# A change to a kernel

A Trainium2 kernel in raw Bass. Each change is traced through the code before it is run; then its result is given, and at the end why.

## The inputs

From the reference program:

~~~python
kernel_name = 'mk_metaformer_d1_conv_nhwc512_7bcb44'
~~~

The reference program's inputs, by name, type and shape:

~~~text
x: float32 [64, 14, 14, 512]
L0_conv_Wu: float32 [512, 1024]
L0_conv_bu: float32 [1024]
L0_conv_Wv: float32 [512, 1024]
L0_conv_bv: float32 [1024]
L0_conv_Wo: float32 [1024, 512]
L0_conv_bo: float32 [512]
L0_conv_rpe_pos_w: float32 [2, 512]
L0_conv_rpe_pos_b: float32 [512]
L0_conv_rpe_w1: float32 [512, 512]
L0_conv_rpe_b1: float32 [512]
L0_conv_rpe_w2: float32 [512, 512]
L0_conv_rpe_b2: float32 [512]
L0_conv_rpe_w3: float32 [512, 512]
L0_conv_rpe_b3: float32 [512]
L0_conv_rpe_out_w: float32 [512, 1024]
L0_conv_rpe_out_b: float32 [1024]
L0_ffn_fc1_w: float32 [2048, 512]
L0_ffn_fc1_b: float32 [2048]
L0_ffn_fc2_w: float32 [256, 2048]
L0_ffn_fc2_b: float32 [256]
~~~

## The kernel

This version passes the check below. Parts that the changes do not touch are left out, as marked.

~~~python
from contextlib import ExitStack
import numpy as np
import concourse.bass as bass
from concourse import mybir
F32 = mybir.dt.float32
F32R = mybir.dt.float32r
U32 = mybir.dt.uint32
ALU = mybir.AluOpType
ACT = mybir.ActivationFunctionType
P = 128
IMAGES, SIDE = 64, 14
POS = SIDE * SIDE
HALF = POS // 2
ROWS_HALF = SIDE // 2
TOKENS = IMAGES * POS
TILES = TOKENS // P
E = 512
EC = E // P
D = 1024
DC = D // P
HID = 2048
HC = HID // P
LL = E // 2
# ... lines 24 to 32 left out
FIRST_PIECES = (0, 20, 40, 58, IMAGES)
MORE_PIECES = tuple(range(0, IMAGES + 1, IMAGES // V_PIECES))
TROWS = ROWS_HALF + SIDE
GT = 4
GROUPS = -(-TILES // GT)
# ... lines 38 to 43 stand in the diff
    PIECE = 2048
    W1_BANKS = LC * HID // 512
    with ExitStack() as ctx:
        sb = lambda n, s, t=F32: ctx.enter_context(nc.sbuf_tensor(n, s, t))
        sem = lambda n: ctx.enter_context(nc.semaphore(n))
        pos = sb("pos", [3, W_REL])
        pos_w = sb("pos_w", [3, E])
        bias = sb("mlp_bias", [1, L - 1, E])
        gamma = sb("gamma", [P, OT])
        bout = sb("bout", [P, D])
        w = [[sb(f"mlp_w{p}{i}", [P, EC, E], F32R) for p in ("hi", "lo")] for i in range(2)]
        wout = env.wv
        H = [[sb(f"mlp_h{p}{i}", [P, EC, OT * P], F32R) for p in ("hi", "lo")] for i in range(2)]
        relu_sq = sb("mlp_relu_sq", [P, 2, 2, W_REL])
        relu, sq = relu_sq[:, 0], relu_sq[:, 1]
        T = sb("mlp_T", [P, OT * P])
# ... lines 60 to 64 left out
        banks = [ctx.enter_context(nc.psum_tensor(f"mlp_ps{i}", [P, 512], F32)) for i in range(8)]
        pos_loaded, bias_loaded, small_loaded, ones_set = (sem(n) for n in ("pos_loaded", "bias_loaded", "small_loaded", "ones_set"))
        w_hi, w_lo = sem("mlp_w_hi"), sem("mlp_w_lo")
        prod, relu_ready, squared, added, lo_ready, summed, rooted = (
# ... lines 69 to 75 left out
        rows = lambda name: d[name].rearrange("(k p) n -> p k n", p=P)
# ... lines 77 to 81 left out
        stage = [env.shared[:, i * PIECE:(i + 1) * PIECE].rearrange("p (k n) -> p k n", k=src.shape[1])
                 for i, (src, _, _) in enumerate(pieces)]
        SPLIT_AT = {(0, 1): 0, (1, 1): 1, (2, 0): 2, (2, 1): 3, (2, 3): 4}
# ... lines 85 to 89 left out
        def _(sp):
# ... lines 91 to 93 left out
            for i in range(len(pieces)):
                sp.dma_start(stage[i], pieces[i][0]).then_inc(staged[i], 16)
# ... lines 96 to 99 left out
            sp.dma_start(bout[:], bass.AP(b.tensor, 0, [[0, P], [1, D]])).then_inc(small_loaded, 16)
            sp.dma_start(interp[:], d["half_interpT"].rearrange("(k p) n -> p k n", p=P)).then_inc(small_loaded, 16)
            sp.dma_start(fc1[1], rows("fc1_wT")[:, 1, :]).then_inc(fc1_loaded[1], 16)
# ... lines 103 to 109 stand in the diff
            for t in range(OT):
                sp.wait_ge(a_ready, 2 * (t + 1))
                n = min(P, NREL - t * P)
                dst = bass.AP(env.a_dram.tensor, t * P * CC, [[CC, n], [NREL * CC, CHUNKS], [1, CC]])
                sp.dma_start(dst, env.a_tile[0:n, t, :].rearrange("p (k c) -> p k c", c=CC)).then_inc(env.a_stored, 16)
            for k in range(2, EC):
                sp.wait_ge(fc1_used, k - 1)
                sp.dma_start(fc1[k % 2], rows("fc1_wT")[:, k, :]).then_inc(fc1_loaded[k % 2], 16)
# ... lines 118 to 122 left out
        def _(pe):
            def three(out, a, b, first, last):
                for i, (p, q) in enumerate(((0, 0), (0, 1), (1, 0))):
                    mm = nc.tensor.matmul(out, a[p], b[q], start=(first and i == 0), stop=(last and i == 2))
# ... lines 127 to 163 left out
            for t in range(OT):
                for n in range(2):
# ... lines 166 to 170 left out
                    for k in range(EC):
                        if t == 0 and n == 0:
                            pe.wait_ge(lo_ready, EC * (L - 1) + k + 1)
                        mm = three(banks[2 * (t % 3) + n][:], [p[:, k, t * P:(t + 1) * P] for p in H[(L - 1) % 2]],
                                   [p[:, k, n * 512:(n + 1) * 512] for p in wout], k == 0, k == EC - 1)
                    mm.then_inc(a_prod, 1)
                if t == 0:
                    pe.wait_ge(added, EC * L)
                    pe.wait_ge(rooted, 2 * (L - 1))
                    for i in range(OT):
                        mm = nc.tensor.matmul(banks[6][:, i:i + 1], T[:, i * P:(i + 1) * P], ones[:], start=True, stop=True)
# ... lines 182 to 185 left out
            for k in range(EC):
                pe.wait_ge(fc1_loaded[k % 2], 16 * (k // 2 + 1))
                for r in range(LC):
                    if fed[k, r]:
                        for n in range(HID // 512):
                            mm = nc.tensor.matmul(banks[HID // 512 * r + n][:], interp[:, k, r * P:(r + 1) * P], fc1[k % 2][:, n * 512:(n + 1) * 512],
# ... lines 192 to 245 left out
        def _(dve):
# ... lines 247 to 270 left out
            for t in range(OT):
                dve.wait_ge(gb_ready, t + 1)
                for n in range(2):
                    dve.wait_ge(a_prod, 2 * t + n + 1)
                    a = env.a_tile[:, t, n * 512:(n + 1) * 512]
                    nc.vector.scalar_tensor_tensor(out=a, in0=banks[2 * (t % 3) + n][:], scalar=coef[:, t:t + 1],
                                                   in1=a, op0=ALU.mult, op1=ALU.add).then_inc(a_ready, 1)
# ... lines 278 to 282 left out
def values(nc, d, env):
    with ExitStack() as ctx:
        sb = lambda n, s, t=F32: ctx.enter_context(nc.sbuf_tensor(n, s, t))
        sem = lambda n: ctx.enter_context(nc.semaphore(n))
        (wvh, wvl), ident = env.wv, env.ident
        bvb = sb("bvb", [P, D])
        minus_half = sb("minus_halfA", [P, 1])
        step_in = sb("step_inA", [P, 1])
        x, x_loaded = env.xA, env.xA_loaded
# ... lines 292 to 297 stand in the diff
        var = [sb(f"varA{i}", [P, 1]) for i in range(2)]
        rstd = [sb(f"rstdA{i}", [P, 1]) for i in range(2)]
        psT = [ctx.enter_context(nc.psum_tensor(f"psTA{i}", [P, E], F32)) for i in range(2)]
        psV = [[ctx.enter_context(nc.psum_tensor(f"psVA{i}{n}", [P, 512], F32)) for n in range(2)] for i in range(2)]
        b_loaded, const_set = sem("bv_loaded"), sem("constA")
        WU_AFTER = 4
        WU_PARTS = EC
        wu_stage = env.x.rearrange("p i c -> p (i c)").rearrange("p (k n) -> p k n", n=D)
        wu_staged, wu_hi, wu_lo = sem("wu_staged"), sem("wu_hi_done"), sem("wu_lo_done")
        v_stored = [sem(f"vA_stored{i}") for i in range(2)]
# ... lines 308 to 319 stand in the diff
        def more_pairs(eng, step, lo, hi):
            with eng.Fori(lo, hi) as j:
                for s in range(2):
                    step(j, s, False)
        @block.sync
# ... lines 325 to 335 stand in the diff
            def first_wu(half):
                if half:
                    sp.wait_ge(wu_lo, WU_PARTS // 2)
                src = d["L0_conv_Wu"].rearrange("(k p) n -> p k n", p=P)[:, half * EC // 2:(half + 1) * EC // 2, :]
                sp.dma_start(wu_stage, src).then_inc(wu_staged, 16)
            def first_x():
                sp.wait_ge(wu_lo, WU_PARTS)
                sp.dma_start(in_pairs(env.x, GT), token_pairs(d["x"], 0, GT)).then_inc(env.x_loaded, 16)
            sp.wait_ge(env.a_stored, 16 * OT)
            sp.wait_ge(env.w1_stored, 16 * LC * HID // 512)
            done = 1
            for i in range(2):
# ... lines 348 to 354 left out
                done = at + WU_AFTER
# ... lines 356 to 362 left out
        def _(pool):
# ... lines 364 to 371 left out
            done = 1
            for i in range(WU_PARTS):
                upto = before_pair(2 * i // WU_PARTS) + WU_AFTER + 1 + 2 * (i % (WU_PARTS // 2))
                more_pairs(pool, root, done, upto)
                done = upto
# ... lines 377 to 384 left out
                done = upto + 1
            more_pairs(pool, root, done, PAIRS)
        @block.vector
        def _(dve):
            def norm(j, s, first):
                t = 2 * j + s
                dve.wait_ge(x_loaded[s], 16 * (j + 1) if not first else 16)
                nc.vector.bn_stats(stat[s][:], x[s][:]).then_inc(chain, 1)
                dve.wait_ge(chain, t + 1)
                nc.vector.memset(step_in[:], 0.0)
                nc.vector.bn_aggr(mv[s][:], stat[s][:]).then_inc(mean_ready, 1)
                dve.wait_ge(mean_ready, t + 1)
                nc.vector.tensor_scalar(var[s][:], mv[s][:, 1:2], LN1_EPS, None, ALU.add).then_inc(var_ready, 1)
                dve.wait_ge(rstd_ready, t + 1)
                if not first:
                    dve.wait_ge(turned, t - 1)
                nc.vector.tensor_scalar(xn[s][:], x[s][:], mv[s][:, 0:1], rstd[s][:], ALU.subtract, ALU.mult).then_inc(normed, 1)
            def low(j, s, first):
                t = 2 * j + s
                dve.wait_ge(hi_ready, t + 1)
                if not first:
                    dve.wait_ge(v_prod, t - 1)
                nc.vector.tensor_tensor(xtl[s][:], psT[s][:], xth[s][:].bitcast(F32), ALU.subtract).then_inc(lo_ready, 1)
            def bias(j, s, first):
                t = 2 * j + s
                dve.wait_ge(v_prod, t + 1)
                if not first:
                    dve.wait_ge(v_stored[s], 16 * j)
                for n in range(2):
                    c = slice(n * 512, (n + 1) * 512)
                    nc.vector.tensor_tensor(v[s][:, c], psV[s][n][:], bvb[:, c], ALU.add).then_inc(v_pre, 1)
            norm(0, 0, True)
            norm(0, 1, True)
            low(0, 0, True)
# ... lines 419 to 426 left out
            with dve.Fori(1, PAIRS - 1) as j:
                for s in range(2):
                    norm(j + 1, s, False)
                    bias(j, s, False)
                    low(j + 1, s, False)
            for s in range(2):
                bias(PAIRS - 1, s, False)
        @block.tensor
        def _(pe):
            def turn(j, s, first):
                t = 2 * j + s
# ... lines 438 to 443 stand in the diff
            def project(j, s, first):
                t = 2 * j + s
                pe.wait_ge(lo_ready, t + 1)
                if not first:
                    pe.wait_ge(v_pre, 2 * (t - 1))
                parts = [(xth[s], wvh), (xth[s], wvl), (xtl[s], wvh)]
                for n in range(2):
                    for k in range(EC):
                        for i, (a, b) in enumerate(parts):
                            mm = nc.tensor.matmul(psV[s][n][:], a[:, k * P:(k + 1) * P], b[:, k, n * 512:(n + 1) * 512],
                                                  start=(k == 0 and i == 0), stop=(k == EC - 1 and i == 2))
                mm.then_inc(v_prod, 1)
# ... lines 456 to 461 left out
            with pe.Fori(1, PAIRS - 1) as j:
                for s in range(2):
                    project(j, s, False)
                    turn(j + 1, s, False)
            for s in range(2):
                project(PAIRS - 1, s, False)
        @block.scalar
        def _(act):
            def high(j, s, first):
                t = 2 * j + s
                act.wait_ge(turned, t + 1)
# ... lines 473 to 494 stand in the diff
        src = env.v_dram.rearrange("(b q) c -> q b c", q=POS)[
            kh * HALF:(kh + 1) * HALF, b0:b1, bass.ds((2 * j + s) * VC, VC)]
        sp.dma_start(env.v[s][:, kh, b0:b1, :], src).then_inc(env.v_loaded[s], 16)
def load_T(sp, nc, env, n, par):
    for p in range(ROWS_HALF):
        src = env.a_rows[bass.ds(n, 1), p]
        sp.dma_start(env.T[par][p * SIDE:(p + 1) * SIDE].rearrange("q (r s) c -> q r (s c)", r=TROWS),
                     src.rearrange("o q r f -> (o q) r f")).then_inc(env.T_loaded[par], 16)
# ... lines 503 to 506 left out
def convolve(nc, d, env):
# ... lines 508 to 512 left out
    with ExitStack() as ctx:
        sb = lambda n, s, t=F32: ctx.enter_context(nc.sbuf_tensor(n, s, t))
        sem = lambda n: ctx.enter_context(nc.semaphore(n))
# ... lines 516 to 562 left out
        def _(pe):
            def chunk(j, s, tt, first):
# ... lines 565 to 569 left out
                for h in range(2):
                    for qq in range(BANKS):
# ... lines 572 to 574 left out
                        for q in (2 * qq, 2 * qq + 1):
                            for kh in range(2):
                                c = h * HQ + q
                                mm = nc.tensor.matmul(bank[h * IMAGES:(h + 1) * IMAGES, (q % 2) * POS:(q % 2 + 1) * POS],
# ... lines 579 to 611 left out
        def _(act):
            evacuate(act, nc.scalar.copy, out_act, 1)
def groups(nc, d, env):
# ... lines 615 to 621 stand in the diff
        sem = lambda n: ctx.enter_context(nc.semaphore(n))
        ident, x, x_loaded = env.ident, env.x, env.x_loaded
        bu, b1 = sb("bu", [P, DC]), sb("b1", [P, HC])
# ... lines 625 to 631 stand in the diff
        u = sb("u", [P, 2, G])
        zh, zl = sb("zh", [P, 2, G], F32R), sb("zl", [P, 2, G], F32R)
        llh, lll = sb("llh", [P, LC, GP], F32R), sb("lll", [P, LC, GP], F32R)
# ... lines 635 to 652 stand in the diff
        ll_prod, llh_ready, lll_ready = sem("ll_prod"), sem("llh_ready"), sem("lll_ready")
        h_prod, h_act, hl_ready, h_used = sem("h_prod"), sem("h_act"), sem("hl_ready"), sem("h_used")
# ... lines 655 to 663 left out
        for src, (hi, lo) in ((d["L0_conv_Wo"], env.wo), (env.w1_dram, env.w1), (d["fc2_wT"], env.w2)):
            src = src.rearrange("(k p) n -> p k n", p=P)
# ... lines 666 to 669 left out
        def stage(i):
            k = pieces[i][0].shape[1]
            return (x1, r)[i % 2].rearrange("p i c -> p (i c)").rearrange("p (k n) -> p k n", k=k)
        def tiles(g):
            return max(0, min(GT, TILES - GT * g)) if g >= 0 else 0
# ... lines 675 to 684 left out
        def _(sp):
            def load_constants():
                for t, name in ((bu, "bu"), (b1, "b1")):
                    sp.dma_start(t[:], d[name]).then_inc(const_loaded, 16)
                for t, name, n in ((bo, "L0_conv_bo", E), (b2, "L0_ffn_fc2_b", LL)):
                    sp.dma_start(t[:], bass.AP(d[name].tensor, 0, [[0, P], [1, n]])).then_inc(const_loaded, 16)
            def load_x(g, nt):
# ... lines 692 to 697 stand in the diff
                    for m in range(YR):
                        load_y(0, m, GT)
                if i >= 2:
                    sp.wait_ge(w_lo, i - 1)
                sp.dma_start(stage(i), src).then_inc(staged[i % 2], 16)
# ... lines 703 to 710 stand in the diff
                        load_y(g, m, cur)
                if nxt:
                    sp.wait_ge(bo_added, GT * g + cur)
                    load_x(g + 1, nxt)
                    for m in range(YR):
                        sp.wait_ge(z_made, halves(g, cur, m + YR + 1))
                        load_y(g + 1, m, nxt)
            iterations(sp, step)
            sp.wait_ge(out_stored, 16 * GROUPS)
        @block.gpsimd
# ... lines 721 to 738 stand in the diff
                    second_root(g - 1, prev)
                for i in range(GT):
                    if cur and i % 2 and i < prev:
# ... lines 742 to 769 stand in the diff
                return mm
            def step(g, cur, prev, last, nxt, age):
                n, pairs = cur * P, prev * P // 2
                def make_u(m):
                    if m == 0:
                        pe.wait_ge(xtl_ready, GT * g + cur)
                    if m >= 2:
                        pe.wait_ge(u_ready, DC * g + m - 1)
                    elif age >= 2:
                        pe.wait_ge(h_act, 2 * HC * (g - 1))
                    for k in range(EC):
                        c = slice(m * P, (m + 1) * P)
                        mm = three(work[m % 2][:, 0:n], [w[:, k, c] for w in env.wu], [t[:, k, 0:n] for t in (xth, xtl)],
                                   k == 0, k == EC - 1)
                    mm.then_inc(u_prod, 1)
                def make_ll():
                    pe.wait_ge(s4_ready, GT // 2 * (g - 1) + prev // 2)
                    if age >= 2:
                        pe.wait_ge(lln_ready, g - 1)
                    for t in range(prev // 2):
                        for c in range(LC):
                            mm = nc.tensor.transpose(ffn[1][:, c * GP + t * P:c * GP + (t + 1) * P],
                                                     s4[:, t, c * P:(c + 1) * P], ident[:])
                    mm.then_inc(ll_prod, 1)
                def use_z(q):
                    if age == 0 and q == 0:
                        pe.wait_ge(w_lo, WO)
# ... lines 797 to 802 stand in the diff
                            mm.then_inc(acc_ready, 1)
                        elif i == cur - 1:
                            mm.then_inc(wo_used, 1)
                def make_h(m):
                    if age == 1 and m == 0:
# ... lines 808 to 810 left out
                    if m >= 2:
                        pe.wait_ge(h_act, 2 * (HC * (g - 1) + m - 1))
                    elif cur:
                        pe.wait_ge(u_ready, DC * g + DC - 1 + m)
                    else:
                        pe.wait_ge(h_act, 2 * HC * (g - 1))
                    for k in range(LC):
                        c = slice(m * P, (m + 1) * P)
                        mm = three(work[m % 2][:, 0:pairs], [w[:, k, c] for w in env.w1], [t[:, k, 0:pairs] for t in (llh, lll)],
                                   k == 0, k == LC - 1)
                    mm.then_inc(h_prod, 1)
                def use_h(q):
                    pe.wait_ge(hl_ready, HC * (g - 1) + q + 1)
                    for t in range(prev // 2):
                        c = slice(t * P, (t + 1) * P)
                        mm = three(ffn[t][:, 0:LL], [h[:, q % HR, c] for h in (hh, hl)], [w[:, q, :] for w in env.w2],
                                   q == 0, q == HC - 1)
                    mm.then_inc(h_used, 1)
                for m in range(DC):
                    if cur:
                        make_u(m)
                    if prev and m == DC - 2:
# ... lines 833 to 835 left out
                if prev:
                    make_h(0)
                    make_h(1)
# ... lines 839 to 860 stand in the diff
            for i in range(GT):
                high(0, i)
# ... lines 863 to 866 left out
            def high_ll(g, pairs):
                act.wait_ge(ll_prod, g)
                nc.scalar.copy(llh[:, :, 0:pairs], ffn[1][:].rearrange("p (c t) -> p c t", c=LC)[:, :, 0:pairs]).then_inc(llh_ready, 1)
            def step(g, cur, prev, last, nxt, age):
                n, pairs = cur * P, prev * P // 2
                if cur:
                    for m in range(DC):
# ... lines 874 to 877 left out
                        if age == 0 and WO + m < len(pieces):
                            split_high(WO + m)
                        if prev and m == DC - 2:
                            high_ll(g, pairs)
                if prev:
                    if not cur:
# ... lines 884 to 891 stand in the diff
                            act.wait_ge(hl_ready, HC * (g - 1) + m - 1)
                        if age >= 2 or m >= HR:
                            act.wait_ge(h_used, HC * (g - 1) + m - HR + 1)
                        for dst in (hf[:, m % 2, 0:pairs], hh[:, m % HR, 0:pairs]):
                            nc.scalar.activation(dst, work[m % 2][:, 0:pairs], ACT.Gelu, bias=b1[:, m:m + 1]).then_inc(h_act, 1)
                if nxt:
                    nc.scalar.activation(warm[:, 0:1], half_col[:], ACT.Silu).then_inc(warmed, 1)
# ... lines 899 to 944 stand in the diff
            for i in range(GT):
                low(0, i)
            for i in range(WO):
                split_low(i)
            nc.vector.memset(half_col[:], 0.5).then_inc(col_set, 1)
# ... lines 950 to 975 stand in the diff
                nc.vector.tensor_tensor(blocks, blocks, add, ALU.add).then_inc(out_ready, 1)
            def step(g, cur, prev, last, nxt, age):
                n, pairs = cur * P, prev * P // 2
                for m in range(DC):
                    if m < last // 2:
# ... lines 981 to 987 stand in the diff
                        if m >= 2:
                            dve.wait_ge(wo_used, (DC - 1) * g + m - 1)
                        elif age:
                            dve.wait_ge(acc_ready, GT * g)
                        for t in range(cur // 2):
                            c = slice(2 * t * P, 2 * (t + 1) * P)
                            z = u[:, m % 2, c]
                            nc.vector.tensor_tensor(z.rearrange("c (e p) -> c e p", e=2), z.rearrange("c (e p) -> c e p", e=2),
                                                    y[:, m % YR, c].rearrange("c (p e) -> c e p", e=2), ALU.mult).then_inc(z_made, 1)
                            dve.wait_ge(z_made, halves(g, cur, m) + t + 1)
                            nc.vector.tensor_copy(zh[:, m % 2, c], z).then_inc(zh_ready, 1)
                            dve.wait_ge(zh_ready, halves(g, cur, m) + t + 1)
# ... lines 1000 to 1014 stand in the diff
                                    second_norm(g - 1, i, age, r)
                    if prev:
                        if m == DC - 2:
                            dve.wait_ge(llh_ready, g)
                            nc.vector.tensor_tensor(lll[:, :, 0:pairs], ffn[1][:].rearrange("p (c t) -> p c t", c=LC)[:, :, 0:pairs],
                                                    llh[:, :, 0:pairs].bitcast(F32), ALU.subtract).then_inc(lll_ready, 1)
                            if last:
                                dve.wait_ge(out_ready, GT // 2 * (g - 1))
                            for t in range(prev // 2):
                                ins = nc.vector.scalar_tensor_tensor(out=lln[:, t, :], in0=s4[:, t, :], scalar=-0.25, in1=b2[:],
                                                                     op0=ALU.mult, op1=ALU.add)
                            ins.then_inc(rest_ready, 1)
                for m in range(HC):
                    if prev:
                        dve.wait_ge(h_act, 2 * (HC * (g - 1) + m + 1))
                        if age >= 2 or m >= HR:
                            dve.wait_ge(h_used, HC * (g - 1) + m - HR + 1)
                        nc.vector.tensor_tensor(hl[:, m % HR, 0:pairs], hf[:, m % 2, 0:pairs], hh[:, m % HR, 0:pairs].bitcast(F32),
# ... lines 1033 to 1050 stand in the diff
                    for t in range(prev // 2):
                        ins = nc.vector.scalar_tensor_tensor(out=lln[:, t, :], in0=ffn[t][:, 0:LL], scalar=0.5, in1=lln[:, t, :],
                                                             op0=ALU.mult, op1=ALU.add)
                    ins.then_inc(lln_ready, 1)
            iterations(dve, step)
def metaformer(nc, d):
    env = Env()
    env.a_dram = nc.dram_tensor("rel_kernel", [CHUNKS, NREL, CC], F32).ap()
# ... lines 1059 to 1064 stand in the diff
        env.a_stored, env.w1_stored = sem("a_stored"), sem("w1_stored")
        env.v_loaded, env.T_loaded = ([sem(f"{n}_loaded{i}") for i in range(2)] for n in ("v", "T"))
        env.x_loaded = sem("x_loaded")
        env.xA_loaded = [sem(f"xA_loaded{i}") for i in range(2)]
        parts = lambda n, s, **side: [ctx.enter_context(nc.sbuf_tensor(f"{n}_{part}", s, F32R, **side)) for part in ("hi", "lo")]
        env.ident = ctx.enter_context(nc.sbuf_tensor("ident", [P, P], F32, side="right"))
        with ExitStack() as first:
            shared = env.shared = first.enter_context(nc.sbuf_tensor("v_chunk0", [P, 2 * IMAGES * VC], F32))
# ... lines 1073 to 1078 left out
            with ExitStack() as second:
                env.wv = [second.enter_context(nc.sbuf_tensor(n, [P, EC, D], F32R)) for n in ("wv_hi", "wv_lo")]
                env.xA = [second.enter_context(nc.sbuf_tensor(f"xA{i}", [P, E], F32)) for i in range(2)]
# ... lines 1082 to 1084 left out
                env.T = [first.enter_context(nc.sbuf_tensor(f"T{i}", [HALF, TROWS * SIDE, CC], F32, side="right")) for i in range(2)]
                values(nc, d, env)
            convolve(nc, d, env)
        env.wo = parts("wo", [P, DC, E])
        env.w1, env.w2 = parts("w1", [P, LC, HID]), parts("w2", [P, HC, LL])
# ... lines 1090 to 1126 left out
~~~

## The check

Each version is built for the chip and then run in the instruction-level simulator with its race detector on. The run must end, and the outputs must be finite and agree with the reference within bounds. A version can fail by a data race, a semaphore race, a deadlock, NaN or inf, wrong values, a read of memory that it has not written, or a refusal by the build. The simulator fills memory that was never written with NaN and refuses most reads of bytes that still belong to an earlier tile.

## Change 1, to the kernel above

~~~diff
--- before.py
+++ after.py
@@ -38,6 +38,8 @@
 LN1_EPS, LN2_EPS, RMS_EPS = 1e-6, 1e-5, 1e-6
 class Env:
     pass
+def pair_rows(rows, j, s):
+    return rows[bass.ds(j * 2 * P, 2 * P), :].rearrange("(p e) c -> p e c", e=2)[:, s, :]
 def rel_mlp(nc, d, env):
     L = 4
     HW = W_REL // 2
@@ -103,7 +105,7 @@
             sp.dma_start(env.wv_stage, rows("L0_conv_Wv")).then_inc(wv_staged, 16)
             sp.dma_start(env.ident[:], d["ident"]).then_inc(wv_staged, 16)
             for i in range(2):
-                sp.dma_start(env.xA[i][:], d["x"][i * P:(i + 1) * P, :]).then_inc(env.xA_loaded[i], 16)
+                sp.dma_start(env.xA[i][:], pair_rows(d["x"], 0, i)).then_inc(env.xA_loaded[i], 16)
             sp.wait_ge(lo_ready, EC * L)
             sp.wait_ge(added, EC * L)
             sp.dma_start(fc1[0], rows("fc1_wT")[:, 0, :]).then_inc(fc1_loaded[0], 16)
@@ -292,6 +294,7 @@
         xn = [sb(f"xnA{i}", [P, E]) for i in range(2)]
         xth = [sb(f"xthA{i}", [P, E], F32R) for i in range(2)]
         xtl = [sb(f"xtlA{i}", [P, E], F32R) for i in range(2)]
+        xt = [sb(f"xtA{i}", [P, E]) for i in range(2)]
         v = [sb(f"vA{i}", [P, D]) for i in range(2)]
         stat = [sb(f"statA{i}", [P, 6]) for i in range(2)]
         mv = [sb(f"mvA{i}", [P, 2]) for i in range(2)]
@@ -308,12 +311,13 @@
         chain, mean_ready, var_ready, rstd_ready = sem("chainA"), sem("meanA"), sem("varA"), sem("rstdA")
         normed, turned, hi_ready, lo_ready = sem("normedA"), sem("turnedA"), sem("hiA"), sem("loA")
         v_prod, v_pre, v_act = sem("v_prod"), sem("v_pre"), sem("v_act")
+        xt_ready, xt_stored = sem("xtA_ready"), [sem(f"xtA_stored{i}") for i in range(2)]
         block = ctx.enter_context(nc.Block())
         PAIRS = TILES // 2
-        def tiles_of(piece):
-            return -(-FIRST_PIECES[piece + 1] * POS // P)
+        def pairs_of(piece):
+            return -(-FIRST_PIECES[piece + 1] * POS // (2 * P))
         def before_pair(piece):
-            return min((tiles_of(piece) + 6) // 2, PAIRS)
+            return min(pairs_of(piece) + 3, PAIRS)
         def first_pair(step):
             for s in range(2):
                 step(0, s, True)
@@ -325,11 +329,10 @@
         def _(sp):
             def load(j, s, first):
                 sp.wait_ge(normed, 2 * j + s - 1)
-                sp.dma_start(x[s][:], d["x"][bass.ds((2 * j + s) * P, P), :]).then_inc(x_loaded[s], 16)
+                sp.dma_start(x[s][:], pair_rows(d["x"], j, s)).then_inc(x_loaded[s], 16)
             def first_v(piece):
-                stored = tiles_of(piece)
                 for s in range(2):
-                    sp.wait_ge(v_stored[s], 16 * ((stored + 1 - s) // 2))
+                    sp.wait_ge(v_stored[s], 16 * pairs_of(piece))
                 load_v(sp, nc, env, 0, 0, piece, FIRST_PIECES)
             b = d["L0_conv_bv"]
             sp.dma_start(bvb[:], bass.AP(b.tensor, 0, [[0, P], [1, D]])).then_inc(b_loaded, 16)
@@ -438,6 +441,7 @@
                 pe.wait_ge(normed, t + 1)
                 if not first:
                     pe.wait_ge(lo_ready, t - 1)
+                    pe.wait_ge(xt_ready, t - 1)
                 for k in range(EC):
                     mm = nc.tensor.transpose(psT[s][:, k * P:(k + 1) * P], xn[s][:, k * P:(k + 1) * P], ident[:])
                 mm.then_inc(turned, 1)
@@ -473,22 +477,32 @@
                 if not first:
                     act.wait_ge(v_prod, t - 1)
                 nc.scalar.copy(xth[s][:], psT[s][:]).then_inc(hi_ready, 1)
+                if not first:
+                    act.wait_ge(xt_stored[s], 16 * j)
+                nc.scalar.copy(xt[s][:], psT[s][:]).then_inc(xt_ready, 1)
+            def store_xt(j, s):
+                t = 2 * j + s
+                act.wait_ge(xt_ready, t + 1)
+                act.dma_start(env.xt_dram[bass.ds(t, 1)].rearrange("o p c -> (o p) c"), xt[s][:]).then_inc(xt_stored[s], 16)
             def silu(j, s, first):
                 t = 2 * j + s
                 act.wait_ge(v_pre, 2 * (t + 1))
                 nc.scalar.activation(v[s][:], v[s][:], ACT.Silu).then_inc(v_act, 1)
                 act.wait_ge(v_act, t + 1)
-                act.dma_start(env.v_dram[bass.ds(t * P, P), :], v[s][:]).then_inc(v_stored[s], 16)
-            high(0, 0, True)
-            high(0, 1, True)
+                act.dma_start(pair_rows(env.v_dram, j, s), v[s][:]).then_inc(v_stored[s], 16)
+            for s in range(2):
+                high(0, s, True)
+                store_xt(0, s)
             with act.Fori(1, PAIRS) as j:
                 for s in range(2):
                     high(j, s, False)
+                    store_xt(j, s)
                     silu(j - 1, s, False)
             for s in range(2):
                 silu(PAIRS - 1, s, False)
             for s in range(2):
                 act.wait_ge(v_stored[s], 16 * PAIRS)
+                act.wait_ge(xt_stored[s], 16 * PAIRS)
 def load_v(sp, nc, env, j, s, piece, bounds=MORE_PIECES):
     b0, b1 = bounds[piece:piece + 2]
     for kh in range(2):
@@ -615,7 +629,7 @@
     G = GT * P
     GP = G // 2
     YR, HR = 4, 3
-    TURN_AT = HC - GT - 1
+    SPLIT_AT = HC - 2 * GT
     with ExitStack() as ctx:
         sb = lambda n, s, t=F32: ctx.enter_context(nc.sbuf_tensor(n, s, t))
         psum = lambda n: ctx.enter_context(nc.psum_tensor(n, [P, 512], F32))
@@ -625,7 +639,8 @@
         bo, b2 = sb("bo", [P, E]), sb("b2", [P, LL])
         minus_half = sb("minus_half", [P, GT])
         step_in, half_col, warm = sb("step_in", [P, 1]), sb("half_col", [P, 1]), sb("warm", [P, 2])
-        xn, x1, r = (sb(n, [P, GT, E]) for n in ("xn", "x1", "r"))
+        x1, r = (sb(n, [P, GT, E]) for n in ("x1", "r"))
+        xt = sb("xt", [P, GT, E])
         s, s4 = sb("s", [P, GT, LL]), sb("s4", [P, GT // 2, LL])
         xth, xtl = sb("xth", [P, EC, G], F32R), sb("xtl", [P, EC, G], F32R)
         y = sb("y", [P, YR, G])
@@ -635,18 +650,15 @@
         hf = sb("hf", [P, 2, GP])
         hh, hl = sb("hh", [P, HR, GP], F32R), sb("hl", [P, HR, GP], F32R)
         lln = sb("lln", [P, 2, LL])
-        stat1, stat2 = sb("stat1", [P, GT, 6]), sb("stat2", [P, GT, 6])
-        mv1, mv2 = sb("mv1", [P, GT, 2]), sb("mv2", [P, GT, 2])
-        var1, var2, rstd1, rstd2 = (sb(n, [P, GT]) for n in ("var1", "var2", "rstd1", "rstd2"))
+        stat, mv, var, rstd = (sb(n, sh) for n, sh in (("stat", [P, GT, 6]), ("mv", [P, GT, 2]), ("var", [P, GT]), ("rstd", [P, GT])))
         acc = [psum(f"acc{i}") for i in range(GT)]
         work = [psum(f"work{i}") for i in range(2)]
         ffn = [psum(f"ffn{i}") for i in range(2)]
         const_loaded, half_set, b2_halved = sem("const_loaded"), sem("half_set"), sem("b2_halved")
         out_stored = sem("out_stored")
         y_loaded = [sem(f"y_loaded{i}") for i in range(YR)]
-        stats1, means1, var1_ready, rstd1_ready = sem("stats1"), sem("means1"), sem("var1_ready"), sem("rstd1_ready")
-        stats2, means2, var2_ready, rstd2_ready = sem("stats2"), sem("means2"), sem("var2_ready"), sem("rstd2_ready")
-        xn_ready, turned, xth_ready, xtl_ready, bo_added = (sem(n) for n in ("xn_ready", "turned", "xth_ready", "xtl_ready", "bo_added"))
+        stats_ready, means_ready, var_ready, rstd_ready = (sem(n) for n in ("stats_ready", "means_ready", "var_ready", "rstd_ready"))
+        xt_loaded, xth_ready, xtl_ready, bo_added = (sem(n) for n in ("xt_loaded", "xth_ready", "xtl_ready", "bo_added"))
         u_prod, u_ready, z_made, zh_ready, zl_ready, wo_used, acc_ready = (
             sem(n) for n in ("u_prod", "u_ready", "z_made", "zh_ready", "zl_ready", "wo_used", "acc_ready"))
         x1_ready, xn2_ready, s_ready, r_ready = (sem(n) for n in ("x1_ready", "xn2_ready", "s_ready", "r_ready"))
@@ -692,6 +704,9 @@
                 sp.dma_start(in_pairs(x, nt), token_pairs(x_rows, g, nt)).then_inc(x_loaded, 16)
             def load_y(g, m, nt):
                 sp.dma_start(y[:, m % YR, 0:nt * P], env.y_dram[m * P:(m + 1) * P, bass.ds(g * G, nt * P)]).then_inc(y_loaded[m % YR], 16)
+            def load_xt(g, nt):
+                sp.dma_start(xt[:, 0:nt, :], env.xt_dram[bass.ds(g * GT, nt)].rearrange("i p c -> p i c")).then_inc(xt_loaded, 16)
+            load_xt(0, GT)
             for i, (src, _, _) in enumerate(pieces):
                 if i == WO:
                     load_constants()
@@ -703,8 +718,11 @@
             def step(g, cur, prev, last, nxt, age):
                 if last:
                     sp.wait_ge(out_ready, GT // 2 * (g - 2) + last // 2)
-                    result = r if prev else xn
+                    result = r if prev else xt
                     sp.dma_start(token_pairs(out_rows, g - 2, last), in_pairs(result, last)).then_inc(out_stored, 16)
+                if nxt:
+                    sp.wait_ge(xtl_ready, GT * g + cur)
+                    load_xt(g + 1, nxt)
                 if cur:
                     for m in range(YR, DC):
                         sp.wait_ge(z_made, halves(g, cur, m - YR + 1))
@@ -721,18 +739,14 @@
         def _(pool):
             nc.gpsimd.memset(minus_half[:], -0.5).then_inc(half_set, 1)
             pool.wait_ge(half_set, 1)
-            def first_norm(g, nt):
-                pool.wait_ge(var1_ready, g + 1)
-                nc.gpsimd.tensor_tensor(rstd1[:, 0:nt], var1[:, 0:nt], minus_half[:, 0:nt], ALU.pow).then_inc(rstd1_ready, 1)
             def second_root(g, nt):
-                pool.wait_ge(var2_ready, g + 1)
-                nc.gpsimd.tensor_tensor(rstd2[:, 0:nt], var2[:, 0:nt], minus_half[:, 0:nt], ALU.pow).then_inc(rstd2_ready, 1)
+                pool.wait_ge(var_ready, g + 1)
+                nc.gpsimd.tensor_tensor(rstd[:, 0:nt], var[:, 0:nt], minus_half[:, 0:nt], ALU.pow).then_inc(rstd_ready, 1)
             def sum_four(g, i, again):
                 pool.wait_ge(s_ready, GT * g + i + 1)
                 if again:
                     pool.wait_ge(rest_ready, g)
                 nc.gpsimd.tensor_tensor(s4[:, i // 2, :], s[:, i - 1, :], s[:, i, :], ALU.add).then_inc(s4_ready, 1)
-            first_norm(0, GT)
             pool.wait_ge(const_loaded, 16 * CONSTS)
             def step(g, cur, prev, last, nxt, age):
                 if cur and prev:
@@ -742,28 +756,19 @@
                         sum_four(g - 1, i, age >= 2)
                     if i < cur:
                         if i == 0:
-                            pool.wait_ge(xn_ready, GT * g + cur)
+                            pool.wait_ge(x_loaded, 16 * (g + 1))
                             if age == 0:
                                 pool.wait_ge(w_lo, len(pieces) - 1)
                         if prev:
                             pool.wait_ge(r_ready, GT * (g - 1) + i + 1)
                         nc.gpsimd.tensor_tensor(x1[:, i, :], x[:, i, :], bo[:], ALU.add).then_inc(bo_added, 1)
-                if nxt:
-                    first_norm(g + 1, nxt)
-                elif cur:
+                if cur and not nxt:
                     second_root(g, cur)
                     for i in range(1, cur, 2):
                         sum_four(g, i, True)
             iterations(pool, step)
         @block.tensor
         def _(pe):
-            def turn(g, i, age):
-                pe.wait_ge(xn_ready, GT * g + i + 1)
-                if age:
-                    pe.wait_ge(x1_ready, GT * (g - 1) + i + 1)
-                for k in range(EC):
-                    mm = nc.tensor.transpose(acc[i][:, k * P:(k + 1) * P], xn[:, i, k * P:(k + 1) * P], ident[:])
-                mm.then_inc(turned, 1)
             def three(out, a, b, first, last):
                 for i, (p, q) in enumerate(((0, 0), (0, 1), (1, 0))):
                     mm = nc.tensor.matmul(out, a[p], b[q], start=(first and i == 0), stop=(last and i == 2))
@@ -797,6 +802,8 @@
                     for i in range(cur):
                         if i % 2 == 0:
                             pe.wait_ge(zl_ready, halves(g, cur, q) + i // 2 + 1)
+                        if age and q == 0:
+                            pe.wait_ge(x1_ready, GT * (g - 1) + i + 1)
                         t = slice(i * P, (i + 1) * P)
                         mm = three(acc[i][:], [z[:, q % 2, t] for z in (zh, zl)], [w[:, q, :] for w in env.wo], q == 0, q == DC - 1)
                         if q == DC - 1:
@@ -839,22 +846,19 @@
                 if cur:
                     use_z(DC - 1)
                 for m in range(2, HC):
-                    if 0 <= m - TURN_AT < nxt:
-                        turn(g + 1, m - TURN_AT, True)
                     if prev:
                         make_h(m)
                         use_h(m - 2)
                 if prev:
                     use_h(HC - 2)
                     use_h(HC - 1)
-            for i in range(GT):
-                turn(0, i, False)
             iterations(pe, step)
         @block.scalar
         def _(act):
             def high(g, i):
-                act.wait_ge(turned, GT * g + i + 1)
-                nc.scalar.copy(xth[:, :, i * P:(i + 1) * P], acc[i][:].rearrange("p (k t) -> p k t", k=EC)).then_inc(xth_ready, 1)
+                if i == 0:
+                    act.wait_ge(xt_loaded, 16 * (g + 1))
+                nc.scalar.copy(xth[:, :, i * P:(i + 1) * P], xt[:, i, :].rearrange("p (k t) -> p k t", k=EC)).then_inc(xth_ready, 1)
             def split_high(i):
                 act.wait_ge(staged[i % 2], 16 * (i // 2 + 1))
                 nc.scalar.copy(pieces[i][1], stage(i)).then_inc(w_hi, 1)
@@ -884,8 +888,8 @@
                         high_ll(g, pairs)
                     nc.scalar.activation(warm[:, 1:2], half_col[:], ACT.Gelu).then_inc(warmed, 1)
                 for m in range(HC):
-                    if 0 <= m - TURN_AT < nxt:
-                        high(g + 1, m - TURN_AT)
+                    if 0 <= m - SPLIT_AT < nxt:
+                        high(g + 1, m - SPLIT_AT)
                     if prev:
                         act.wait_ge(h_prod, HC * (g - 1) + m + 1)
                         if age >= 2 or m >= 2:
@@ -899,46 +903,37 @@
             iterations(act, step)
         @block.vector
         def _(dve):
-            def statistics(g, lo, hi, src, stat, done):
+            def statistics(lo, hi):
                 for i in range(lo, hi):
-                    nc.vector.bn_stats(stat[:, i, :], src[:, i, :]).then_inc(done, 1)
-            def variances(g, nt, stat, stats, mv, means, var, eps, done):
-                dve.wait_ge(stats, GT * g + nt)
+                    nc.vector.bn_stats(stat[:, i, :], x1[:, i, :]).then_inc(stats_ready, 1)
+            def variances(g, nt):
+                dve.wait_ge(stats_ready, GT * g + nt)
                 nc.vector.memset(step_in[:], 0.0)
                 for i in range(nt):
-                    nc.vector.bn_aggr(mv[:, i, :], stat[:, i, :]).then_inc(means, 1)
-                dve.wait_ge(means, GT * g + nt)
-                nc.vector.tensor_scalar(var[:, 0:nt], mv[:, 0:nt, 1], eps, None, ALU.add).then_inc(done, 1)
-            def norm(i):
-                nc.vector.tensor_scalar(xn[:, i, :], x[:, i, :], mv1[:, i, 0:1], rstd1[:, i:i + 1],
-                                        ALU.subtract, ALU.mult).then_inc(xn_ready, 1)
+                    nc.vector.bn_aggr(mv[:, i, :], stat[:, i, :]).then_inc(means_ready, 1)
+                dve.wait_ge(means_ready, GT * g + nt)
+                nc.vector.tensor_scalar(var[:, 0:nt], mv[:, 0:nt, 1], LN2_EPS, None, ALU.add).then_inc(var_ready, 1)
             def low(g, i):
                 dve.wait_ge(xth_ready, GT * g + i + 1)
                 t = slice(i * P, (i + 1) * P)
-                nc.vector.tensor_tensor(xtl[:, :, t], acc[i][:].rearrange("p (k t) -> p k t", k=EC),
+                nc.vector.tensor_tensor(xtl[:, :, t], xt[:, i, :].rearrange("p (k t) -> p k t", k=EC),
                                         xth[:, :, t].bitcast(F32), ALU.subtract).then_inc(xtl_ready, 1)
             def second_norm(g, i, age, result):
                 if i == 0:
-                    dve.wait_ge(rstd2_ready, g + 1)
+                    dve.wait_ge(rstd_ready, g + 1)
                     if age >= 2:
                         dve.wait_ge(s4_ready, GT // 2 * g)
                         if result is r:
                             dve.wait_ge(out_stored, 16 * g)
                         else:
-                            dve.wait_ge(turned, GT * g + tiles(GROUPS - 1))
-                nc.vector.tensor_scalar(result[:, i, :], x1[:, i, :], mv2[:, i, 0:1], rstd2[:, i:i + 1],
+                            dve.wait_ge(xtl_ready, GT * g + tiles(GROUPS - 1))
+                nc.vector.tensor_scalar(result[:, i, :], x1[:, i, :], mv[:, i, 0:1], rstd[:, i:i + 1],
                                         ALU.subtract, ALU.mult).then_inc(xn2_ready, 1)
                 dve.wait_ge(xn2_ready, GT * g + i + 1)
                 even_odd = result[:, i, :].rearrange("p (c e) -> p c e", e=2)
                 nc.vector.tensor_tensor(s[:, i, :], even_odd[:, :, 0], even_odd[:, :, 1], ALU.add).then_inc(s_ready, 1)
                 dve.wait_ge(s_ready, GT * g + i + 1)
                 nc.vector.tensor_tensor(result[:, i, :], result[:, i, :], x1[:, i, :], ALU.add).then_inc(r_ready, 1)
-            dve.wait_ge(x_loaded, 16)
-            statistics(0, 0, GT, x, stat1, stats1)
-            variances(0, GT, stat1, stats1, mv1, means1, var1, LN1_EPS, var1_ready)
-            dve.wait_ge(rstd1_ready, 1)
-            for i in range(GT):
-                norm(i)
             def split_low(i):
                 dve.wait_ge(w_hi, i + 1)
                 nc.vector.tensor_tensor(pieces[i][2], stage(i), pieces[i][1].bitcast(F32), ALU.subtract).then_inc(w_lo, 1)
@@ -950,26 +945,12 @@
             dve.wait_ge(const_loaded, 16 * CONSTS)
             nc.vector.tensor_scalar(b2[:], b2[:], 0.5, None, ALU.mult).then_inc(b2_halved, 1)
             dve.wait_ge(b2_halved, 1)
-            def next_norm(g, nt, stage):
-                if stage in (0, 1):
-                    if stage == 0:
-                        dve.wait_ge(x_loaded, 16 * (g + 1))
-                    statistics(g, 2 * stage, min(2 * stage + 2, nt), x, stat1, stats1)
-                elif stage == 2:
-                    variances(g, nt, stat1, stats1, mv1, means1, var1, LN1_EPS, var1_ready)
-                else:
-                    if stage == 3:
-                        dve.wait_ge(rstd1_ready, g + 1)
-                        dve.wait_ge(turned, GT * g)
-                    for i in range(2 * (stage - 3), min(2 * (stage - 3) + 2, nt)):
-                        norm(i)
             def first_sum(g, i):
                 dve.wait_ge(acc_ready, GT * g + i + 1)
                 dve.wait_ge(bo_added, GT * g + i + 1)
                 nc.vector.tensor_tensor(x1[:, i, :], acc[i][:], x1[:, i, :], ALU.add).then_inc(x1_ready, 1)
-            NORM_AT = (4, 5, 6, 8, 9)
             SECOND_NORM_AT = {3: (0, 1), 4: (2,), 5: (3,)}
-            FIRST_NORM_AT = {6: (0, 1), 7: (2, 3, 4)}
+            LAST_NORM_AT = 4
             def add_sum(g, t, r):
                 blocks = r[:, 2 * t:2 * t + 2, :].rearrange("p e (c w) -> p e c w", w=2)
                 add = lln[:, t, :].unsqueeze(1).unsqueeze(3).broadcast_to([P, 2, LL, 2])
@@ -981,7 +962,7 @@
                         if m == 0:
                             dve.wait_ge(lln_ready, g - 1)
                             dve.wait_ge(r_ready, GT * (g - 2) + last)
-                        add_sum(g - 2, m, r if prev else xn)
+                        add_sum(g - 2, m, r if prev else xt)
                     if cur:
                         dve.wait_ge(u_ready, DC * g + m + 1)
                         dve.wait_ge(y_loaded[m % YR], 16 * (DC // YR * g + m // YR + 1))
@@ -1000,15 +981,12 @@
                             nc.vector.tensor_tensor(zl[:, m % 2, c], z, zh[:, m % 2, c].bitcast(F32), ALU.subtract).then_inc(zl_ready, 1)
                         if age == 0 and WO + m < len(pieces):
                             split_low(WO + m)
-                        if age == 0 and m in FIRST_NORM_AT:
-                            for stage_of_norm in FIRST_NORM_AT[m]:
-                                next_norm(g + 1, nxt, stage_of_norm)
                     if prev and cur:
                         if 0 < m < 3:
                             dve.wait_ge(x1_ready, GT * (g - 1) + prev)
-                            statistics(g - 1, 2 * m - 2, min(2 * m, prev), x1, stat2, stats2)
+                            statistics(2 * m - 2, min(2 * m, prev))
                             if m == 2:
-                                variances(g - 1, prev, stat2, stats2, mv2, means2, var2, LN2_EPS, var2_ready)
+                                variances(g - 1, prev)
                         elif m in SECOND_NORM_AT:
                             for i in SECOND_NORM_AT[m]:
                                 if i < prev:
@@ -1033,18 +1011,16 @@
                                                 ALU.subtract).then_inc(hl_ready, 1)
                     if m < cur:
                         first_sum(g, m)
-                    if nxt and age and m in NORM_AT:
-                        next_norm(g + 1, nxt, NORM_AT.index(m))
                     if cur and not nxt:
-                        if m == NORM_AT[0]:
+                        if m == LAST_NORM_AT:
                             dve.wait_ge(x1_ready, GT * g + cur)
-                            statistics(g, 0, cur, x1, stat2, stats2)
-                        elif m == NORM_AT[1]:
-                            variances(g, cur, stat2, stats2, mv2, means2, var2, LN2_EPS, var2_ready)
-                        elif 0 <= m - NORM_AT[2] < cur:
-                            second_norm(g, m - NORM_AT[2], age, xn)
-                    if 0 <= m - TURN_AT < nxt:
-                        low(g + 1, m - TURN_AT)
+                            statistics(0, cur)
+                        elif m == LAST_NORM_AT + 1:
+                            variances(g, cur)
+                        elif 0 <= m - (LAST_NORM_AT + 2) < cur:
+                            second_norm(g, m - (LAST_NORM_AT + 2), age, xt)
+                    if 0 <= m - SPLIT_AT < nxt:
+                        low(g + 1, m - SPLIT_AT)
                 if prev:
                     dve.wait_ge(h_used, HC * g)
                     dve.wait_ge(rest_ready, g)
@@ -1059,6 +1035,7 @@
     env.v_dram = nc.dram_tensor("v_scratch", [TOKENS, D], F32).ap()
     env.y_dram = nc.dram_tensor("y_scratch", [D, TOKENS], F32).ap()
     env.a_rows = bass.AP(env.a_dram.tensor, 0, [[NREL * CC, CHUNKS], [REL * CC, ROWS_HALF], [CC, SIDE], [REL * CC, TROWS], [1, SIDE * CC]])
+    env.xt_dram = nc.dram_tensor("xt_scratch", [TILES, P, E], F32).ap()
     env.w1_dram = nc.dram_tensor("w1_scratch", [LL, HID], F32).ap()
     with ExitStack() as ctx:
         sem = lambda n: ctx.enter_context(nc.semaphore(n))
~~~

### Trace

1. The diff, hunk by hunk.
- `pair_rows`: rows j·256+2p+s of a tensor.
- `rel_mlp`: first `xA` loads use `pair_rows`.
- `values`: new `xt[0..1]`, `xt_ready`, `xt_stored[s]`; `pairs_of` replaces `tiles_of`; `load`, `first_v` and the v store go by pairs; `turn` waits `xt_ready`; ACT copies `psT[s]` to `xt[s]` and stores it to `xt_dram[t]`.
- `groups`: `SPLIT_AT` = 16−8 = 8 replaces `TURN_AT` = 11; `xt` replaces `xn`; first-norm buffers and semaphores go; `xt_loaded`, `load_xt` are new.
- SP: `load_xt(g+1)` after `xtl_ready`; the last result is `xt`.
- Pool: `first_norm` goes; waits `x_loaded` in place of `xn_ready`.
- PE: `turn` goes; `use_z` waits `x1_ready`.
- ACT `high`, DVE `low` read `xt` instead of `acc[i]`; `second_norm` waits `xtl_ready`; `next_norm` goes.
- `xt_dram` [98, 128, 512] is declared.

2. Layout. TILES = 98, PAIRS = 49, GROUPS = 25, last group has 2 tiles. Tile t = 2j+s holds token 256j+2p+s on partition p. The `groups` code views y as `"c (p e) -> c e p"` over 256 columns, so tile 2t+e column p is token 256t+2p+e. The layouts agree. `xt_dram[t]` holds `psT`, free order (k t), which is the order `high` rearranges. The v store uses the same `pair_rows`, so `v_dram` keeps natural token order. Both norms use `LN1_EPS`.

3. `first_v` counts. Piece 0: 20·196 = 3920 tokens, ⌈3920/256⌉ = 16 pairs; each `v_stored[s]` counts one store per pair, so 16·16 covers tokens to 4095. Piece 3: 12544/256 = 49 = PAIRS. `before_pair(0)` = 19, formerly (31+6)//2 = 18; `before_pair(1)` = 31+3 = 34, formerly (62+6)//2 = 34. Loads up to pair 18 precede a wait on pair 15's store, so no cycle is visible. The SP and Pool loop lines are partly left out.

4. Who touches `psT[s]` in `values` for tile t? PE `turn` writes it and raises `turned` to t+1. The readers:
- ACT: `act.wait_ge(turned, t + 1)`, then `nc.scalar.copy(xth[s][:], psT[s][:]).then_inc(hi_ready, 1)`.
- DVE `low`: `dve.wait_ge(hi_ready, t + 1)`, then `tensor_tensor(xtl[s][:], psT[s][:], xth[s]...)`.
- New, ACT: `nc.scalar.copy(xt[s][:], psT[s][:]).then_inc(xt_ready, 1)`, directly behind the `xth` copy.
`psT[s]` is [128, 512] fp32, one whole bank on all four quadrants.

5. Is the new ACT read ordered against the DVE read? Before the change `hi_ready` put ACT's only read ahead of DVE's. Now run t = 0: the `xth` copy completes, `hi_ready` = 1. DVE's `low(0, 0, True)` is released by that value. ACT, with `first` true, has no wait before the second copy and reads `psT[0]` next. `low` has no wait on `xt_ready`; the second copy has no wait on `lo_ready`. For a middle trip, j = 10, s = 0, t = 20: `low` waits `hi_ready` ≥ 21 and `v_prod` ≥ 19; the copy waits `xt_stored[0]` ≥ 160, the store of tile 18. Neither wait involves the other engine's read of tile 20. At t = 97 the same holds. The two reads are unordered on every trip.

6. Does read against read count? The Trainium skill, "PSUM — Partial Sum Buffer", states that any two different engines on one bank and quadrant at once raise the collision error, ScalarE read with VectorE read included, and that colliding readers mostly get wrong data. Its rule is to guard by bank and quadrant. The new `pe.wait_ge(xt_ready, t - 1)` protects only the next PE write: at t = 2 it needs `xt_ready` ≥ 1 and `lo_ready` ≥ 1, both reads of tile 0. It does not order the reads with each other. This is a PSUM bank conflict on `psT[0]` from tile 0 on.

7. `xt[s]` in `values`. The store waits `xt_ready` ≥ t+1, the copy's own completion. The overwrite at pair j waits `xt_stored[s]` ≥ 16j, one semaphore per slot with one DMA in flight. The final wait of 16·49 on ACT covers all stores before the block ends. ACT issuing a plain fp32 DMA is legal.

8. `xt` in `groups`. `load_xt(0)` gives `xt_loaded` = 16; `high(0, 0)` waits for it. `low(g, i)` waits `xth_ready` ≥ 4g+i+1, which follows that wait. `load_xt(g+1)` waits `xtl_ready` ≥ 4g+cur: every `low` of group g, each behind its `high`, so both readers are finished. `xt_loaded` ≥ 16(g+2) can only be met by that load, since the following one needs `low(g+1)`. At g = 23, nxt = 2 and rows 96..97 are in bounds.

9. Last group. `second_norm(24, i, age, xt)` overwrites `xt` after `xtl_ready` ≥ 96+2 = 98, the total number of `low` calls. That closes the overwrite; the store follows `out_ready`.

10. `xth`/`xtl` overwrite, with `turned` gone. `high(g+1, i)` at m = 8+i writes `xth`, read by PE `make_u(g)`. For prev > 0 ACT has waited on `h_prod` for m = 0..7, and PE issues `make_h` after all `make_u`; matmuls complete in program order per the Trainium skill, "TensorE: Matmul & The Clock Gate". For g = 0 the order must come from ACT's wait for `u_prod`; those lines are left out. DVE `low(g)` reading `xth` precedes `load_xt(g+1)`, hence `high(g+1)`. `xtl` is written after `xth_ready`, inheriting the same order.

11. `acc[i]`. `use_z` at q = 0 waits `x1_ready` ≥ 4(g−1)+i+1, DVE's `first_sum` read of the previous group. `first_sum` waits `acc_ready`. No other engine touches the bank now.

12. `x` and the statistics. Pool waits `x_loaded` ≥ 16(g+1) before `x1 = x + bo`; `load_x(g+1)` waits `bo_added` ≥ 4g+cur, and Pool is the only reader left. `stat`, `mv`, `var`, `rstd` are the renamed second set with counts 4g+nt and g+1. At g = 24 Pool runs `second_root(23)` then `second_root(24)`, `var_ready` ≥ 24 and 25; `variances(24)` follows DVE's wait on `rstd_ready` ≥ 24, so `var` is free. SP order in `step`: `xtl_ready` ≥ 4g+cur was produced in step g−1, so no cycle.

13. Space. `values` grows by 2·512·4 = 4096 bytes per partition; its total cannot be formed from the printed lines. `groups` swaps `xn` for an equal `xt` and shrinks.

14. Weighing. Layout, counts and the `groups` rewiring close on printed lines, but for the left-out lines named in steps 3 and 10. The fault that remains is step 5: ScalarE and VectorE reading the bank `psT[s]` with nothing between them, on every tile, first at t = 0 of `values`. A refusal for space is possible but unsupported. The forecast is failure by a PSUM bank conflict, reported as a data race.

Verdict before the run: it fails with a data race (chance of passing: 14 in 100).

### Result

The version failed with a data race.

~~~text
PsumBankConflict: PSUM bank conflict (core 0): DVE READ(psTA0) and the earlier Activation READ(psTA0) both use PSUM bank 0, partitions 0-31, and nothing orders them: the earlier instruction is Activation instruction #121 and engine DVE is only synchronized with Activation instructions through #120.
Prior Instruction I-1784 : ACT TensorCopy out=[dt.float32@xtA0_set:[[512, 128], [1, 512]]] in=[dt.float32@psTA0_set:[[512, 128], [1, 512]]]  update:S[xtA_ready]++1
Current Instruction I-1450 : DVE TensorTensor wait:S[hiA]>=1 out=[dt.float32r@xtlA0_set:[[512, 128], [1, 512]]] in=[dt.float32@psTA0_set:[[512, 128], [1, 512]], dt.float32@xthA0_set:[[512, 128], [1, 512]]] op=AluOpType.subtract  update:S[loA]++1
~~~

## Trying a fix

Step 5 found this fault. The Activation read of `psTA0`, #121 (I-1784), is the `xt[s]` copy. DVE's I-1450 is `low`, whose wait `hiA` >= 1 reaches only #120, the `xth` copy. `low` must also wait for the copy's `xt_ready`; this keeps the existing ACT order.

~~~diff
--- before.py
+++ after.py
@@ -406,4 +406,5 @@
                 t = 2 * j + s
                 dve.wait_ge(hi_ready, t + 1)
+                dve.wait_ge(xt_ready, t + 1)
                 if not first:
                     dve.wait_ge(v_prod, t - 1)
~~~

`xt_ready` reaches t + 1 only when ACT has finished both reads of tile t, so DVE's read follows them, and `turn` still waits for both engines. The copy waits only for the store of the slot's previous tile, which needs nothing from `low(t)`, so no cycle appears. ACT alone raises the count, in order. What remains is a fault hidden in the later rewiring of `groups` or in left-out lines; steps 8 to 12 found none. Chance of passing: 84 in 100.

The patched version passed the check.

The run confirms that the added `xt_ready` wait in `low` removes the conflict; the patched version was not run on a chip. The patch cures the fault. It gives up the overlap of `low` with the `xt` copy of the same tile, and `low` now also sits behind the `xt_stored[s]` wait in front of that copy. An `act.wait_ge(lo_ready, t + 1)` before the copy would be another place, untried, holding ACT instead.

## Why change 1 failed

The Trainium skill, "PSUM — Partial Sum Buffer", forbids two engines on one bank and quadrant at once, even when both only read. Before the change the `xth` copy was ScalarE's only read of the bank, so `hi_ready` sufficed. The page reports an error status and mostly wrong reads when such accesses overlap, so on a chip an overlap here could give wrong values too (not run).

The trace in hindsight. Steps 5 and 6 decided it, and both hold. Step 3 (the SP and Pool loops) and step 10 (g = 0) rested on left-out lines. The first result settles step 13's doubt: the build accepted the extra 4096 bytes per partition. The patched version leaves `groups` and the pair counts as the change set them, so steps 3 and 8 to 12 met no fault in the simulator. On a chip they are not run.

To carry over. When a change adds an access to a PSUM tile on one engine, check that it is ordered before or after every access by another engine to the same bank and quadrant, for example by waits, direct or through a chain. A wait that reaches only the instruction just before it does not cover it, and read against read counts as a conflict.
